# A change to a kernel

A Trainium2 kernel in raw Bass. Each change is traced through the code before it is run; then its result is given, and at the end why.

## The kernel

This version passes the check below. Parts that the changes do not touch are left out, as marked.

~~~python
from contextlib import ExitStack, contextmanager
import numpy as np
import concourse.bass as bass
from concourse import mybir
F32 = mybir.dt.float32
I32 = mybir.dt.int32
U16 = mybir.dt.uint16
BF16 = mybir.dt.bfloat16
ALU = mybir.AluOpType
ACT = mybir.ActivationFunctionType
AX = mybir.AxisListType
P = 128
D = 128
H = 4
C = D // H
# ... lines 16 to 18 left out
GR = G * P
META = ED + 2
MSG = D + H
ROW0 = MSG + H
ROW1 = D + 1
EPS = 1e-5
NEG = -3.0e38
# ... lines 26 to 38 left out
    for step in range(ways * start):
# ... lines 40 to 43 left out
    for step in range(ways * end, n + depth - 1):
# ... lines 45 to 48 left out
    def mark(self, ins):
        ins.then_inc(self.sem, 1)
        self.k += 1
    def wait(self):
        self.eng.wait_ge(self.sem, self.base + self.k)
    def step(self, ins):
        self.mark(ins)
        self.wait()
def build(nc, x, src, dst, ea, ln1g, ln1b, wq, bq, wk, bk, wv, bv, we, wskip, bskip, wbeta,
          ln2g, ln2b, w1, b1, w2, b2, wl, bl, out):
    N, E = x.shape[0], src.shape[0]
    NGN = -(-N // GR)
    NGE = -(-E // GR)
    TE, EP = NGE * G, NGE * GR
    HI = N // P + 1
    RB = max(r for r in range(1, P + 1) if TE % r == 0)
    NB = TE // RB
    HB = -(-HI // P)
    assert N >= 3 * GR and NGE >= 4 and E % 16 == 0 and N < 65536 and TE <= 512 and HI <= 512
# ... lines 68 to 77 left out
    through_d = dram("through_d", [TE])
# ... lines 79 to 83 left out
    node_row_d = dram("node_row_d", [HI * P], I32)
    dinv_d = dram("dinv_d", [HI * P])
    with ExitStack() as top:
# ... lines 87 to 101 left out
        ident = sb("ident", [P, P])
        tri = sb("tri", [P, P])
        ones = sb("ones", [P, P])
        src_col = sb("src_col", [P, TE], I32)
        dst_col = sb("dst_col", [P, TE], I32)
        lohi = sb("lohi", [P, TE, 2])
        meta = sb("meta", [P, TE, META])
# ... lines 109 to 111 left out
        deg = sb("deg", [P, HI])
# ... lines 113 to 131 left out
        headmap = sb("headmap", [H, D])
        fix_at = sb("fix_at", [RB, NB], I32)
        through = sb("through", [P, TE])
        node_row = sb("node_row", [P, NGN, G], I32)
        dinv = sb("dinv", [P, NGN, G])
        with phase() as (ctx, t, s):
# ... lines 138 to 154 left out
            lohi_i = t("lohi_i", [P, TE, 2], I32)
# ... lines 156 to 174 left out
            thr_set, rows_set = s("thr_set"), s("rows_set")
# ... lines 176 to 300 left out
            with block:
                @block.sync
                def _(sp):
                    nodes_a_sync(sp)
                    sp.wait_ge(rows_set, 3)
# ... lines 306 to 311 left out
                    sp.dma_start(through[:], through_d.unsqueeze(0).broadcast_to([P, TE])).then_inc(thr_in, 16)
# ... lines 313 to 331 left out
                def _(pool):
                    chain = Chain(pool, pool_step)
                    g = nc.gpsimd
                    chain.mark(g.memset(ident[:], 0.0))
# ... lines 336 to 339 left out
                    chain.mark(g.affine_select(out=ident[:], in_=ident[:], compare_op=ALU.not_equal, fill=1.0, base=0,
# ... lines 341 to 350 left out
                def _(dve):
# ... lines 352 to 364 left out
                    v.tensor_copy(d16[:], dstf[:, :, 1:P + 1]).then_inc(rows_set, 1)
# ... lines 366 to 370 left out
                    v.tensor_scalar(pf[:], pf[:], NEG, None, ALU.mult).then_inc(rows_set, 1)
                    v.tensor_scalar(pb[:], pb[:], NEG, None, ALU.mult).then_inc(rows_set, 1)
# ... lines 373 to 415 left out
                    chain.step(v.tensor_tensor(wb_row[:], wb[:, 1, :], wb[:, 2, :], ALU.subtract))
# ... lines 417 to 430 left out
                def _(pe):
# ... lines 432 to 434 left out
                    for b in range(NB):
                        if b >= 2:
                            pe.wait_ge(cols_copied, b - 1)
                        t_.transpose(pbank[b % 2][:, 0:RB], srcf[:, b, :], ident[0:RB, 0:RB])
                        t_.transpose(pbank[b % 2][:, P:P + RB], dstf[:, b, 1:P + 1], ident[0:RB, 0:RB]).then_inc(cols_t, 1)
                    for b in range(NB):
                        if b >= 2:
                            pe.wait_ge(ea_copied, b - 1)
                        for j in range(ED):
                            last = t_.transpose(pbank[2 + b % 2][:, j * P:j * P + RB],
                                                eaw[:, b, :].rearrange("r (e j) -> r e j", j=ED)[:, :, j], ident[0:RB, 0:RB])
# ... lines 446 to 449 left out
                    t_.transpose(pbank[7][0:ED, 0:D], rawe[:], ident[:]).then_inc(we_t, 1)
                    for n in range(8):
                        last = t_.transpose(pbank[4 + n // 4][:, n % 4 * D:(n % 4 + 1) * D], raw[:, n, :], ident[:])
# ... lines 453 to 455 left out
                    for n in range(4):
                        last = t_.transpose(pbank[0][:, n * D:(n + 1) * D], raw2[:, n * D:(n + 1) * D], ident[:])
                    last.then_inc(w_t, 1)
                    t_.transpose(pbank[1][:, 0:D], raw[:, 8, :], ident[:]).then_inc(w_t, 1)
# ... lines 460 to 466 left out
        with phase() as (ctx, t, s):
# ... lines 468 to 475 left out
            alpha = t("alpha", [P, 2, G, H])
            v_sb = t("v_sb", [P, 2, G, D])
            penf_sb, penb_sb = t("penf_sb", [G * H, 2, P]), t("penb_sb", [G * H, 2, P])
            dst_sb = t("dst_sb", [P, 2, GR], U16)
            run_max, seg_max = t("run_max", [G * H, P]), t("seg_max", [G * H, P])
            below, weight = t("below", [G * H, P]), t("weight", [G * H, P])
            msgs = t("msgs", [P, 2, G, MSG])
            same = t("same", [P, 2, G, P])
            is_lo, is_hi = t("is_lo", [P, 2, G, P], BF16), t("is_hi", [P, 2, G, HI], BF16)
# ... lines 485 to 488 left out
            p_alpha, p_back, p_ea = p_small[0:G * H, 0:P], p_small[:, P:P + 2 * G * H], p_small[0:G * META, 256:256 + P]
            gathered = [[s(f"gathered{a}{b}") for b in range(4)] for a in range(2)]
            dst_in, pen_in, stored = ([s(f"{n}{a}") for a in range(2)] for n in ("e0_dst_in", "e0_pen_in", "e0_stored"))
            turned, z_copied, projected, valued, q_ready, scored, v_copied = (s(n) for n in ("turned", "z_copied", "projected", "valued", "q_ready", "scored", "v_copied"))
# ... lines 493 to 501 left out
            with block:
                @block.gpsimd
                def _(pool):
                    def gather(g, slot, use):
# ... lines 506 to 509 left out
                        for u in range(4):
                            at_least(pool, turned, 4 * g + u - 7)
# ... lines 512 to 520 left out
                def _(sp):
                    def half(new, old):
                        if new:
# ... lines 524 to 529 left out
                            for to, of in ((penf_sb, pen_f), (penb_sb, pen_b)):
                                rows = of[bass.ds(g * GR, GR)].rearrange("(t e) -> t e", t=G).unsqueeze(1).broadcast_to([G, H, P])
# ... lines 532 to 542 left out
                def _(pe):
                    t_ = nc.tensor
                    def turn_ea(g, slot, use):
# ... lines 546 to 548 left out
                        t_.transpose(p_ea, metag[:, slot].rearrange("p t j -> p (t j)"), ident[:]).then_inc(ea_turned, 1)
                    def turn(g, slot, use, u):
                        pe.wait_ge(gathered[slot][u], 64 * (use + 1))
                        at_least(pe, z_copied, 4 * g + u - 1)
                        for j, z in enumerate((zs, zd)):
                            for k in range(2):
                                last = t_.transpose(p_tr[u % 2][:, (2 * j + k) * P:(2 * j + k + 1) * P], z[:, slot, 2 * u + k], ident[:])
                        last.then_inc(turned, 1)
# ... lines 557 to 572 left out
                    def count(g, slot, use, u):
                        pe.wait_ge(counted, 4 * g + u + 1)
                        for k in (2 * u, 2 * u + 1):
                            first = isinstance(g, int) and g == 0 and k == 0
                            final = isinstance(g, int) and g == NGE - 1 and k == G - 1
                            last = t_.matmul(p_deg[:, 0:HI], is_lo[:, slot, k], is_hi[:, slot, k], start=first, stop=final)
# ... lines 579 to 585 left out
                    def half(new, old):
# ... lines 587 to 589 left out
                        if old:
                            pe.wait_ge(alpha_ready, old[0] + 1)
                            pe.wait_ge(ea_ready, old[0] + (2 if new else 1))
                            t_.transpose(p_alpha, alpha[:, old[1]].rearrange("p t h -> p (t h)"), ident[:]).then_inc(alpha_turned, 1)
# ... lines 594 to 596 left out
                        if old:
# ... lines 598 to 600 left out
                            t_.transpose(p_back[:, 0:G * H], weight[:], ident[0:G * H, 0:G * H])
                            t_.transpose(p_back[:, G * H:2 * G * H], seg_max[:], ident[0:G * H, 0:G * H]).then_inc(back_turned, 1)
# ... lines 603 to 623 left out
                def _(act):
                    a = nc.scalar
                    def copy_z(g, slot, use, u):
                        act.wait_ge(turned, 4 * g + u + 1)
# ... lines 628 to 636 left out
                    def half(new, old):
# ... lines 638 to 650 left out
                        if old:
                            act.wait_ge(back_turned, g + 1)
                            at_least(act, summed, 4 * (g - 1))
                            a.activation(msgs[:, slot, :, D:MSG], p_back[:, 0:G * H].rearrange("p (t h) -> p t h", t=G), ACT.Copy).then_inc(weights_ready, 1)
                            at_least(act, stored[slot], 16 * use)
                            a.activation(rows_sb[:, slot, :, MSG:ROW0], p_back[:, G * H:2 * G * H].rearrange("p (t h) -> p t h", t=G), ACT.Copy).then_inc(weights_ready, 1)
# ... lines 657 to 674 left out
                def _(dve):
                    v = nc.vector
                    def score(g, slot, use, u):
# ... lines 678 to 684 left out
                        last = v.tensor_reduce(alpha[:, slot, 2 * u:2 * u + 2].rearrange("p t h -> p (t h)"),
                                               prod[:].rearrange("p t (h c) -> p (t h) c", h=H), AX.X, ALU.add)
                        last.then_inc(alpha_ready if u == 3 else prod_ready, 1)
                    def compare(g, slot, use, u):
# ... lines 689 to 695 left out
                        for k in (2 * u, 2 * u + 1):
                            v.tensor_scalar(is_lo[:, slot, k], iota16[:, 0:P], lohig[:, slot, k, 0:1], None, ALU.is_equal)
                            last = v.tensor_scalar(is_hi[:, slot, k], iota16[:, 0:HI], lohig[:, slot, k, 1:2], None, ALU.is_equal)
                        last.then_inc(counted, 1)
                    def message(g, slot, use, u):
# ... lines 701 to 703 left out
                        w = msgs[:, slot, 2 * u:2 * u + 2, D:MSG].unsqueeze(3).broadcast_to([P, 2, H, C])
                        v.tensor_tensor(msgs[:, slot, 2 * u:2 * u + 2, 0:D].rearrange("p t (h c) -> p t h c", h=H),
                                        v_sb[:, slot, 2 * u:2 * u + 2].rearrange("p t (h c) -> p t h c", h=H), w, ALU.mult).then_inc(msg_ready, 1)
                    def scan(g, slot, use):
                        dve.wait_ge(alpha_turned, g + 1)
                        dve.wait_ge(pen_in[slot], 32 * (use + 1))
                        at_least(dve, weighted, g)
                        at_least(dve, back_turned, g)
                        v.tensor_tensor_scan(run_max[:], penf_sb[:, slot], p_alpha, NEG, ALU.add, ALU.max).then_inc(scanned, 1)
                        dve.wait_ge(scanned, 3 * g + 1)
                        v.tensor_tensor_scan(seg_max[:, ::-1], penb_sb[:, slot, ::-1], run_max[:, ::-1], NEG, ALU.add, ALU.max).then_inc(scanned, 1)
                        dve.wait_ge(scanned, 3 * g + 2)
                        v.tensor_tensor(below[:], p_alpha, seg_max[:], ALU.subtract).then_inc(scanned, 1)
                    def half(new, old):
                        if new:
                            g, slot, use = new
                            at_least(dve, ea_turned, g - 1)
                            v.tensor_copy(metag[:, slot], meta[:, bass.ds(g * G, G)]).then_inc(meta_ready, 1)
                            v.tensor_copy(lohig[:, slot], lohi[:, bass.ds(g * G, G)]).then_inc(meta_ready, 1)
                        if old:
                            scan(*old)
                            dve.wait_ge(meta_ready, 2 * old[0] + 2)
                            compare(*old, 0)
                        for u in range(4):
                            if new:
                                score(*new, u)
                            if old:
                                message(*old, u)
                                if u < 3:
                                    compare(*old, u + 1)
                    v.memset(wea1[:], 0.0).then_inc(zeroed, 1)
                    v.memset(wea[:], 0.0).then_inc(zeroed, 1)
                    chain = Chain(dve, e0_step)
                    chain.mark(v.memset(ones3[:], 1.0))
                    for row, n, parts, times in ((b2_row[:], D, b2_parts, 4), (bsk_row[0:3, :], D + 1, bsk_parts, 2)):
                        chain.step(v.tensor_copy(part1[:, 0:n], row))
                        chain.step(v.tensor_tensor(rest[:, 0:n], row, part1[:, 0:n], ALU.subtract))
                        chain.step(v.tensor_copy(part2[:, 0:n], rest[:, 0:n]))
                        chain.step(v.tensor_tensor(rest[:, 0:n], rest[:, 0:n], part2[:, 0:n], ALU.subtract))
                        chain.step(v.tensor_copy(part3[:, 0:n], rest[:, 0:n]))
                        chain.step(v.tensor_scalar(mixed3[:, 0:n], part1[:, 0:n], ident[0:3, 0:1], None, ALU.mult))
                        chain.step(v.scalar_tensor_tensor(mixed3[:, 0:n], part2[:, 0:n], ident[0:3, 1:2], mixed3[:, 0:n], ALU.mult, ALU.add))
                        chain.step(v.scalar_tensor_tensor(mixed3[:, 0:n], part3[:, 0:n], ident[0:3, 2:3], mixed3[:, 0:n], ALU.mult, ALU.add))
                        for j in range(times):
                            chain.mark(v.tensor_copy(parts[:, j * n:(j + 1) * n], mixed3[:, 0:n]))
                        chain.wait()
                    pipeline(dve, NGE, 2, half)
                    dve.wait_ge(deg_done, 4 * NGE)
                    v.tensor_copy(deg[:], p_deg[:, 0:HI]).then_inc(prod_ready, 1)
                    dve.wait_ge(prod_ready, 3 * NGE + 1)
        with phase() as (ctx, t, s):
            pbank = [ctx.enter_context(nc.psum_tensor(f"pm{n}", [P, 512], F32)) for n in range(8)]
            first_r, last_r = t("first_r", [RB, NB, ROW0]), t("last_r", [RB, NB, ROW0])
            before_r, joined = t("before_r", [RB, NB, ROW0]), t("joined", [RB, NB, ROW0])
            cum, tot = t("cum", [P, HI]), t("tot", [P, HI])
            none, row_f, dinv_f = t("none", [P, HI]), t("row_f", [P, HI]), t("dinv_f", [P, HI])
            deg1, root, some = t("deg1", [P, HI]), t("root", [P, HI]), t("some", [P, HI])
            row_i, dinv_r = t("row_i", [P, HB, P], I32), t("dinv_r", [P, HB, P])
            msg_t, den_t, max_t = t("msg_t", [D, TE]), t("den_t", [H, TE]), t("max_t", [H, TE])
            stop4, decay, gain = t("stop4", [H, TE]), t("decay", [H, TE]), t("gain", [H, TE])
            msg_c, den_c, max_c = t("msg_c", [D, TE + 1]), t("den_c", [H, TE + 1]), t("max_c", [H, TE + 1])
            top_m, wf, wb_ = t("top_m", [RB, NB, H]), t("wf", [RB, NB, H]), t("wb_", [RB, NB, H])
            part = t("part", [RB, NB, MSG])
            ends_in, tables_out, tables_in, fixed = s("m_ends_in"), s("m_tables_out"), s("m_tables_in"), s("m_fixed")
            pe_t, act_x, dve_s, powed = s("m_pe"), s("m_act"), s("m_dve"), s("m_powed")
            deg_ready, cum_ready, rows_t, rows_set = s("deg_ready"), s("cum_ready"), s("rows_t"), s("m_rows_set")
            turned, copied, exps_in, expanded, back, joined_s = s("m_turned"), s("m_copied"), s("exps_in"), s("expanded"), s("m_back"), s("m_joined")
            chained, floats = s("chained"), s("m_floats")
# ... lines 772 to 777 stand in the diff
                def _(sp):
                    ends = rows0[0:EP, :].rearrange("(b r e) c -> r b e c", b=NB, r=RB)
                    sp.dma_start(first_r[:], ends[:, :, 0, :]).then_inc(ends_in, 16)
                    sp.dma_start(last_r[:], ends[:, :, P - 1, :]).then_inc(ends_in, 16)
                    sp.wait_ge(rows_set, HB)
                    for b in range(HB):
                        n = min(P, HI - b * P)
                        for table, rows in ((node_row_d, row_i), (dinv_d, dinv_r)):
                            sp.dma_start(table[b * P * P:(b * P + n) * P].rearrange("(h l) -> h l", l=P), rows[0:n, b, :]).then_inc(tables_out, 16)
                    sp.wait_ge(tables_out, 32 * HB)
                    load_table(sp, node_row_d, node_row)
                    sp.wait_ge(tables_in, 64)
                @block.gpsimd
                def _(pool):
                    pool.wait_ge(joined_s, 1)
                    for b in range(NB):
                        pool.indirect_dma_start(out=rows0, out_offset=bass.IndirectOffsetOnAxis(ap=fix_at[:, b:b + 1], axis=0),
                                                in_=joined[:, b, :], in_offset=None, bounds_check=EP - 1, oob_is_err=False).then_inc(fixed, 16)
                    pool.wait_ge(fixed, 16 * NB)
                @block.tensor
                def _(pe):
                    t_ = nc.tensor
                    t_.matmul(pbank[0][:, 0:HI], tri[:], deg[:], start=True, stop=True)
                    t_.matmul(pbank[1][:, 0:HI], ones[:], deg[:], start=True, stop=True).then_inc(pe_t, 1)
                    pe.wait_ge(ends_in, 32)
                    for b in range(NB):
                        cols = slice(b * RB, (b + 1) * RB)
                        t_.transpose(pbank[2][:, cols], last_r[:, b, 0:D], ident[0:RB, 0:RB])
# ... lines 806 to 821 stand in the diff
                        at = b % 3 * ROW0
                        o = pbank[b // 3][0:RB, :]
                        t_.transpose(o[:, at:at + D], msg_c[:, cols], ident[:])
                        t_.transpose(o[:, at + D:at + MSG], den_c[:, cols], ident[0:H, 0:H])
                        last = t_.transpose(o[:, at + MSG:at + ROW0], max_c[:, cols], ident[0:H, 0:H])
                    last.then_inc(back, 1)
                @block.scalar
                def _(act):
# ... lines 830 to 843 stand in the diff
                    chain = Chain(dve, dve_s)
# ... lines 845 to 850 stand in the diff
                    chain.step(v.tensor_tensor(tot[:], tot[:], pbank[1][:, 0:HI], ALU.subtract))
                    chain.step(v.tensor_tensor(cum[:], tot[:], pbank[0][:, 0:HI], ALU.add))
                    chain.step(v.scalar_tensor_tensor(cum[:], cum[:], -1.0, some[:], ALU.add, ALU.mult))
                    v.tensor_tensor(cum[:], cum[:], none[:], ALU.add).then_inc(floats, 1)
                    dve.wait_ge(powed, 1)
                    chain.step(v.reciprocal(row_f[:], root[:]))
                    chain.step(v.tensor_tensor(root[:], row_f[:], row_f[:], ALU.mult))
# ... lines 858 to 881 stand in the diff
                    dve.wait_ge(exps_in, 2)
                    chain.wait()
                    v.tensor_tensor_scan(den_c[:, 1:TE + 1], decay[:], den_t[:], 0.0, ALU.mult, ALU.add).then_inc(chained, 1)
# ... lines 885 to 890 stand in the diff
                        chain.mark(v.tensor_copy(before_r[:, b, :], pbank[b // 3][0:RB, at:at + ROW0]))
                    chain.wait()
                    chain.step(v.tensor_tensor(top_m[:], first_r[:, :, MSG:ROW0], before_r[:, :, MSG:ROW0], ALU.max))
                    chain.mark(v.tensor_copy(joined[:, :, MSG:ROW0], top_m[:]))
                    v.tensor_tensor(wf[:], first_r[:, :, MSG:ROW0], top_m[:], ALU.subtract).then_inc(copied, 1)
                    v.tensor_tensor(wb_[:], before_r[:, :, MSG:ROW0], top_m[:], ALU.subtract).then_inc(copied, 1)
                    dve.wait_ge(act_x, 4)
                    for o, rows, w in ((joined, first_r, wf), (part, before_r, wb_)):
                        chain.mark(v.tensor_tensor(o[:, :, D:MSG], rows[:, :, D:MSG], w[:], ALU.mult))
                        for b in range(NB):
                            chain.mark(v.tensor_tensor(o[:, b, 0:D].rearrange("r (h c) -> r h c", h=H), rows[:, b, 0:D].rearrange("r (h c) -> r h c", h=H),
                                                       w[:, b, :].unsqueeze(2).broadcast_to([RB, H, C]), ALU.mult))
                    chain.wait()
                    v.tensor_tensor(joined[:, :, 0:MSG], joined[:, :, 0:MSG], part[:], ALU.add).then_inc(joined_s, 1)
        with phase() as (ctx, t, s):
            ps = lambda name: ctx.enter_context(nc.psum_tensor(name, [P, 512], F32))
            WAYS = 4
            x_sb = t("xb", [P, WAYS, G, D])
            agg = t("agg", [P, 2, G, ROW0])
            at_n = t("at_n", [P, 2, G], I32)
            norm = t("normb", [P, 2, 4, G])
            h_sb, z_sb = t("hb", [P, 2, G, D]), t("zb", [P, G, D])
            z_t = t("ztb", [P, 2, 4, P])
            den, recip, wa_sum = t("den", [P, G, H]), t("recip", [P, G, H]), t("wa_sum", [P, 2, G])
            attn, hat, wa_prod = t("attn", [P, 2, G, D]), t("hat", [P, 2, G, D]), t("wa_prod", [P, G, D])
            diff = t("diff", [P, G, D])
            logit, gate_e, gate_1, gate = t("logit", [P, G]), t("gate_e", [P, G]), t("gate_1", [P, G]), t("gate", [P, G])
            x_l = t("x_l", [P, 2, G, D])
            six2, mv2, var2 = t("six2", [P, G, 6]), t("mv2", [P, G, 2]), t("var2", [P, G])
            six3, mv3, var3 = t("six3", [P, G, 6]), t("mv3", [P, G, 2]), t("var3", [P, G])
            norm2 = t("norm2", [P, 2, 2, G])
            norm3 = t("norm3", [P, 2, 5, G])
            z2, z2_t = t("z2", [P, G, D]), t("z2_t", [P, 2, 4, P])
            act1 = t("act1", [P, 2, 4, 4 * P])
            x_xl = t("x_xl", [P, 2, G, D])
            x1_sb, h2_sb = t("x1b", [P, 2, G, D]), t("h2b", [P, 2, G, ROW1])
            p_zt, p_z2t = ps("p_zt"), ps("p_z2t")
            p_skip = [ps("p_skip0"), ps("p_skip1")]
            p_f1 = [ps("p_f10"), ps("p_f11")]
            p_f2 = [ps("p_f20"), ps("p_f21")]
            S = {n: s("b_" + n) for n in (
                "at_ready tab_ready h_ready z_ready zt_turned zt_copied skipped skip_ready recips attn_ready "
                "wa_ready gate_exp hat_ready xxl_ready xl_ready bn2 var2 rstd2 norm2_ready "
                "gates norm3s z2_ready z2_turned z2_copied f1_done f1_copied f2_done y_ready bn3 var3 rstd3 norm3_ready h2_ready").split()}
            x_in = [s(f"b_x_in{a}") for a in range(WAYS)]
            agg_in, x1_out, h2_out = ([s(f"b_{n}{a}") for a in range(2)] for n in ("agg_in", "x1_out", "h2_out"))
            def flow(eng, half):
                def split(*groups):
                    half(*[(v[0], v[1] % 2, 2 * v[2] + v[1] // 2, v[1], v[2]) if v else None for v in groups])
                pipeline(eng, NGN, 6, split, WAYS)
            block = nc.Block()
            with block:
                @block.sync
                def _(sp):
                    def half(load, prep, gating, mlp, ending, last):
                        if load:
                            g, slot, use, x_slot, x_use = load
                            at_least(sp, S["xxl_ready"], g - WAYS + 1)
# ... lines 949 to 971 left out
                def _(pool):
# ... lines 973 to 976 left out
                    def half(load, prep, gating, mlp, ending, last):
# ... lines 978 to 985 left out
                        if mlp:
                            g, slot, use, x_slot, x_use = mlp
                            pool.wait_ge(S["xl_ready"], g + 1)
                            at_least(pool, S["y_ready"], 2 * (g - 1))
                            nc.gpsimd.tensor_tensor(x_xl[:, slot], x_sb[:, x_slot], x_l[:, slot], ALU.add).then_inc(S["xxl_ready"], 1)
                        if prep:
                            g, slot, use, *_ = prep
                            pool.wait_ge(S["attn_ready"], g + 1)
                            pool.wait_ge(S["h_ready"], 2 * g + 2)
                            at_least(pool, S["xl_ready"], g - 1)
                            nc.gpsimd.tensor_tensor(hat[:, slot], attn[:, slot], h_sb[:, slot], ALU.add).then_inc(S["hat_ready"], 1)
                        if gating:
                            g, slot, use, *_ = gating
                            pool.wait_ge(S["var2"], g + 1)
                            at_least(pool, S["z2_ready"], 2 * (g - 1))
                            nc.gpsimd.tensor_tensor(norm2[:, slot, 0], var2[:], half_neg[:, 0:G], ALU.pow).then_inc(S["rstd2"], 1)
                        if ending:
                            g, slot, use, *_ = ending
                            pool.wait_ge(S["var3"], g + 1)
                            at_least(pool, S["h2_ready"], g - 1)
                            nc.gpsimd.tensor_tensor(norm3[:, slot, 0], var3[:], half_neg[:, 0:G], ALU.pow).then_inc(S["rstd3"], 1)
                    flow(pool, half)
                @block.tensor
                def _(pe):
                    t_ = nc.tensor
                    def turn_z2(g, slot, q):
                        pe.wait_ge(S["z2_ready"], 2 * g + q + 1)
                        at_least(pe, S["z2_copied"], 2 * g + q)
                        for k in range(4):
                            last = t_.transpose(p_z2t[:, k * P:(k + 1) * P], z2[:, 4 * q + k], ident[:])
                        last.then_inc(S["z2_turned"], 1)
                    def turn_z(g, slot, q):
                        pe.wait_ge(S["z_ready"], 2 * g + q + 1)
                        at_least(pe, S["zt_copied"], 2 * g + q)
                        for k in range(4):
                            last = t_.transpose(p_zt[:, k * P:(k + 1) * P], z_sb[:, 4 * q + k], ident[:])
                        last.then_inc(S["zt_turned"], 1)
                    def skips(g, u):
                        pe.wait_ge(S["zt_copied"], 2 * g + u // 2 + 1)
                        at_least(pe, S["skip_ready"], 4 * g + u - 1)
                        hold(pe, held)
                        t_.matmul(p_skip[u % 2][:, 0:2 * (D + 1)], ones3[:], bsk_parts[:], start=True, stop=False)
                        for k in range(2):
                            last = t_.matmul(p_skip[u % 2][:, k * (D + 1):(k + 1) * (D + 1)], z_t[:, u // 2, 2 * (u % 2) + k], wsk_t[:], start=False, stop=(k == 1))
                        last.then_inc(S["skipped"], 1)
                    def up(g, q, chunks):
                        pe.wait_ge(S["z2_copied"], 2 * g + q + 1)
                        for c in chunks:
                            at_least(pe, S["f1_copied"], 8 * g + 4 * q + c - 1)
                            t_.matmul(p_f1[c % 2][:, :], w1_t[:, c * P:(c + 1) * P], z2_t[:, q].rearrange("p a b -> p (a b)"),
                                      start=True, stop=True).then_inc(S["f1_done"], 1)
                    def down(g, q):
                        at_least(pe, S["y_ready"], 2 * (g - 1) + q + 1)
                        pe.wait_ge(S["f1_copied"], 8 * g + 4 * q + 4)
                        hold(pe, held)
                        t_.matmul(p_f2[q][:, :], ones3[:], b2_parts[:], start=True, stop=False)
                        for k in range(4):
                            for c in range(4):
                                last = t_.matmul(p_f2[q][:, k * D:(k + 1) * D], act1[:, q, c, k * P:(k + 1) * P], w2_t[:, c], start=False, stop=(k == 3 and c == 3))
                        last.then_inc(S["f2_done"], 1)
# ... lines 1046 to 1060 stand in the diff
                        if prep:
                            turn_z(prep[0], prep[1], 0)
                        if mlp:
                            down(mlp[0], 1)
                        if prep:
                            turn_z(prep[0], prep[1], 1)
                    flow(pe, half)
                @block.scalar
                def _(act):
                    a = nc.scalar
                    def h_of(g, slot, use, x_slot, x_use, q):
                        if q == 0:
                            act.wait_ge(x_in[x_slot], 16 * (x_use + 1))
                            act.wait_ge(S["tab_ready"], g + 1)
                            at_least(act, S["hat_ready"], g - 1)
                            at_least(act, S["z_ready"], 2 * (g - 1))
                        for k in range(4 * q, 4 * q + 4):
                            last = a.activation(h_sb[:, slot, k], x_sb[:, x_slot, k], ACT.Relu, bias=norm[:, slot, 1, k:k + 1], scale=norm[:, slot, 0, k:k + 1])
                        last.then_inc(S["h_ready"], 1)
                    def z2_of(g, slot, q):
                        act.wait_ge(S["norm2_ready"], g + 1)
                        at_least(act, S["z2_turned"], 2 * (g - 1) + q + 1)
                        for k in range(4 * q, 4 * q + 4):
                            last = a.activation(z2[:, k], x_l[:, slot, k], ACT.Identity, bias=norm2[:, slot, 1, k:k + 1], scale=norm2[:, slot, 0, k:k + 1])
                        last.then_inc(S["z2_ready"], 1)
                    def copy_z2(g, q):
                        act.wait_ge(S["z2_turned"], 2 * g + q + 1)
                        at_least(act, S["f1_done"], 8 * (g - 1) + 4 * q + 4)
                        a.activation(z2_t[:, q].rearrange("p a b -> p (a b)"), p_z2t[:, :], ACT.Copy).then_inc(S["z2_copied"], 1)
                    def copy_z(g, q):
                        act.wait_ge(S["zt_turned"], 2 * g + q + 1)
                        at_least(act, S["skipped"], 4 * (g - 1) + 2 * q + 2)
                        a.activation(z_t[:, q].rearrange("p a b -> p (a b)"), p_zt[:, :], ACT.Copy).then_inc(S["zt_copied"], 1)
                    def relus(g, q, chunks):
                        at_least(act, S["f2_done"], 2 * (g - 1) + q + 1)
                        for c in chunks:
                            act.wait_ge(S["f1_done"], 8 * g + 4 * q + c + 1)
                            a.activation(act1[:, q, c], p_f1[c % 2][:, :], ACT.Relu, bias=b1_col[:, c:c + 1]).then_inc(S["f1_copied"], 1)
                    def half(load, prep, gating, mlp, ending, last):
                        if mlp:
                            copy_z2(mlp[0], 0)
                            z2_of(mlp[0], mlp[1], 1)
                        if gating:
                            act.wait_ge(S["skip_ready"], 4 * gating[0] + 4)
                            a.activation(gate_e[:], logit[:], ACT.Exp, scale=-1.0).then_inc(S["gate_exp"], 1)
                        if mlp:
                            relus(mlp[0], 0, (0, 1))
                            copy_z2(mlp[0], 1)
                            relus(mlp[0], 0, (2, 3))
                        if mlp:
                            relus(mlp[0], 1, range(4))
                        if last:
                            g, slot, use, *_ = last
                            act.wait_ge(S["norm3_ready"], g + 1)
                            at_least(act, h2_out[slot], 16 * use)
                            for k in range(G):
                                a.activation(h2_sb[:, slot, k, 0:D], x1_sb[:, slot, k], ACT.Relu, bias=norm3[:, slot, 3, k:k + 1], scale=norm3[:, slot, 2, k:k + 1])
                            a.activation(h2_sb[:, slot, :, D], norm3[:, slot, 4], ACT.Copy).then_inc(S["h2_ready"], 1)
                        if prep:
                            copy_z(prep[0], 0)
                        if gating:
                            z2_of(gating[0], gating[1], 0)
# ... lines 1123 to 1129 left out
                def _(dve):
                    v = nc.vector
                    def half(load, prep, gating, mlp, ending, last):
# ... lines 1133 to 1144 left out
                        if gating:
                            g, slot, use, *_ = gating
                            dve.wait_ge(S["wa_ready"], 2 * g + 2)
                            for u in range(4):
                                dve.wait_ge(S["skipped"], 4 * g + u + 1)
                                both = p_skip[u % 2][:, 0:2 * (D + 1)].rearrange("p (t c) -> p t c", t=2)
                                v.tensor_tensor(diff[:, 2 * u:2 * u + 2], both[:, :, 0:D], attn[:, slot, 2 * u:2 * u + 2], ALU.subtract)
                                v.tensor_tensor(logit[:, 2 * u:2 * u + 2], both[:, :, D], wa_sum[:, slot, 2 * u:2 * u + 2], ALU.add).then_inc(S["skip_ready"], 1)
                        if prep:
# ... lines 1154 to 1159 left out
                            v.tensor_tensor(attn[:, slot].rearrange("p t (h c) -> p t h c", h=H), agg[:, slot, :, 0:D].rearrange("p t (h c) -> p t h c", h=H),
                                            recip[:].unsqueeze(3).broadcast_to([P, G, H, C]), ALU.mult).then_inc(S["attn_ready"], 1)
                        if gating:
                            g, slot, use, *_ = gating
# ... lines 1164 to 1199 left out
                        if gating:
                            g, slot, use, *_ = gating
# ... lines 1202 to 1216 left out
                        if ending:
# ... lines 1218 to 1221 left out
                            v.tensor_copy(norm3[:, slot, 4], dinv[:, bass.ds(g, 1)].rearrange("p a t -> p (a t)")).then_inc(S["norm3s"], 1)
# ... lines 1223 to 1304 left out
        with phase() as (ctx, t, s):
            pbank = [ctx.enter_context(nc.psum_tensor(f"pn{n}", [P, 512], F32)) for n in range(4)]
            first_r, last_r, joined = t("first1", [RB, NB, ROW1]), t("last1", [RB, NB, ROW1]), t("joined1", [RB, NB, ROW1])
            sum_t, one_t = t("sum_t", [D, TE]), t("one_t", [1, TE])
            sum_c, one_c = t("sum_c", [D, TE + 1]), t("one_c", [1, TE + 1])
            ends_in, turned, copied, chained, back, joined_s, fixed = (s("n_" + n) for n in ("ends_in", "turned", "copied", "chained", "back", "joined", "fixed"))
            block = nc.Block()
            with block:
# ... lines 1313 to 1318 left out
                def _(pe):
                    t_ = nc.tensor
                    pe.wait_ge(ends_in, 32)
                    for b in range(NB):
                        cols = slice(b * RB, (b + 1) * RB)
                        t_.transpose(pbank[0][:, cols], last_r[:, b, 0:D], ident[0:RB, 0:RB])
                        last = t_.transpose(pbank[1][0:1, cols], last_r[:, b, D:ROW1], ident[0:RB, 0:RB])
                    last.then_inc(turned, 1)
                    pe.wait_ge(chained, 2)
                    for b in range(NB):
                        cols, at = slice(b * RB, (b + 1) * RB), b % 3 * ROW1
                        t_.transpose(pbank[2 + b // 3][0:RB, at:at + D], sum_c[:, cols], ident[:])
                        last = t_.transpose(pbank[2 + b // 3][0:RB, at + D:at + ROW1], one_c[:, cols], ident[0:1, 0:1])
                    last.then_inc(back, 1)
                @block.vector
                def _(dve):
                    v = nc.vector
                    dve.wait_ge(turned, 1)
                    v.memset(sum_c[:, 0:1], 0.0)
                    v.memset(one_c[:, 0:1], 0.0)
                    v.tensor_copy(sum_t[:], pbank[0][:, 0:TE])
                    v.tensor_copy(one_t[:], pbank[1][0:1, 0:TE]).then_inc(copied, 1)
                    dve.wait_ge(copied, 1)
                    v.tensor_tensor_scan(sum_c[:, 1:TE + 1], through[:], sum_t[:], 0.0, ALU.mult, ALU.add).then_inc(chained, 1)
                    v.tensor_tensor_scan(one_c[:, 1:TE + 1], through[0:1, :], one_t[:], 0.0, ALU.mult, ALU.add).then_inc(chained, 1)
# ... lines 1344 to 1355 left out
        with phase() as (ctx, t, s):
# ... lines 1357 to 1367 left out
            S = {n: s("c_" + n) for n in (
                "at_ready tab_ready h2_ready mixed_ready hb_ready base_ready turned copied multiplied total_ready leaky_ready out_ready").split()}
# ... lines 1370 to 1372 left out
            with block:
# ... lines 1374 to 1406 left out
                def _(act):
                    a = nc.scalar
                    def half(ahead, new):
# ... lines 1410 to 1418 left out
                        if new:
                            g, slot, use = new
                            for q in range(2):
                                act.wait_ge(S["turned"], 2 * g + q + 1)
                                at_least(act, S["multiplied"], 2 * (g - 1) + q + 1)
                                a.activation(m_t[:, q].rearrange("p a b -> p (a b)"), p_mt[q][:, :], ACT.Copy).then_inc(S["copied"], 1)
                    pipeline(act, NGN, 2, half, WAYS)
                @block.tensor
                def _(pe):
                    t_ = nc.tensor
                    def half(new):
                        g, slot, use = new
                        pe.wait_ge(S["mixed_ready"], g + 1)
                        for q in range(2):
                            at_least(pe, S["copied"], 2 * (g - 1) + q + 1)
                            for k in range(4):
                                last = t_.transpose(p_mt[q][:, k * P:(k + 1) * P], mixed[:, 4 * q + k], ident[:])
                            last.then_inc(S["turned"], 1)
                        for q in range(2):
                            pe.wait_ge(S["copied"], 2 * g + q + 1)
# ... lines 1439 to 1444 left out
                def _(dve):
                    v = nc.vector
                    def half(ahead, new, old):
                        if ahead:
# ... lines 1449 to 1452 left out
                            v.tensor_copy(dinv_g[:, slot], dinv[:, bass.ds(g, 1)].rearrange("p a t -> p (a t)")).then_inc(S["tab_ready"], 1)
                        if new:
# ... lines 1455 to 1457 left out
                            at_least(dve, S["turned"], 2 * g)
# ... lines 1459 to 1496 left out
~~~

## The check

Each version is built for the chip and then run in the instruction-level simulator with its race detector on. The run must end, and the outputs must be finite and agree with the reference within bounds. A version can fail by a data race, a semaphore race, a deadlock, NaN or inf, wrong values, a read of memory that it has not written, or a refusal by the build. The simulator fills memory that was never written with NaN and refuses most reads of bytes that still belong to an earlier tile.

## Change 1, to the kernel above

~~~diff
--- before.py
+++ after.py
@@ -772,6 +772,8 @@
             def load_table(eng, table, cols):
                 eng.dma_start(cols[:, 0:NGN - 1, :], table[0:(NGN - 1) * GR].rearrange("(g p t) -> p g t", p=P, t=G)).then_inc(tables_in, 16)
                 eng.dma_start(cols[:, NGN - 1, :], table[N - GR:N].rearrange("(p t) -> p t", t=G)).then_inc(tables_in, 16)
+            def turned_rows(b):
+                return pbank[5 if b < 2 else 0][:, b % 2 * 2 * P:(b % 2 + 1) * 2 * P]
             block = nc.Block()
             with block:
                 @block.sync
@@ -806,16 +808,15 @@
                         t_.transpose(pbank[3][0:H, cols], last_r[:, b, D:MSG], ident[0:RB, 0:RB])
                         last = t_.transpose(pbank[4][0:H, cols], last_r[:, b, MSG:ROW0], ident[0:RB, 0:RB])
                     last.then_inc(turned, 1)
-                    for b in range(HB):
-                        n = min(P, HI - b * P)
-                        pe.wait_ge(floats, 2)
-                        if b:
-                            pe.wait_ge(rows_set, b)
-                        t_.transpose(pbank[5][0:n, 0:P], cum[:, b * P:b * P + n], ident[:])
-                        t_.transpose(pbank[5][0:n, P:2 * P], dinv_f[:, b * P:b * P + n], ident[:]).then_inc(rows_t, 1)
                     pe.wait_ge(exps_in, 2)
                     t_.matmul(pbank[6][:, 0:TE], headmap[:], decay[:], start=True, stop=True)
                     t_.matmul(pbank[7][:, 0:TE], headmap[:], gain[:], start=True, stop=True).then_inc(expanded, 1)
+                    pe.wait_ge(floats, 2)
+                    for b in range(HB):
+                        n = min(P, HI - b * P)
+                        t_.transpose(turned_rows(b)[0:n, 0:P], cum[:, b * P:b * P + n], ident[:])
+                        last = t_.transpose(turned_rows(b)[0:n, P:2 * P], dinv_f[:, b * P:b * P + n], ident[:])
+                    last.then_inc(rows_t, 1)
                     pe.wait_ge(chained, 2)
                     for b in range(NB):
                         cols = slice(b * RB, (b + 1) * RB)
@@ -830,14 +831,14 @@
                     a = nc.scalar
                     act.wait_ge(deg_ready, 1)
                     a.activation(root[:], deg1[:], ACT.Sqrt).then_inc(powed, 1)
-                    act.wait_ge(tables_out, 32 * HB)
-                    load_table(act, dinv_d, dinv)
                     act.wait_ge(copied, 2)
                     a.activation(decay[:], decay[:], ACT.Exp, scale=SCALE).then_inc(act_x, 1)
                     a.activation(gain[:], gain[:], ACT.Exp, scale=SCALE).then_inc(act_x, 1)
                     act.wait_ge(copied, 4)
                     a.activation(wf[:], wf[:], ACT.Exp, scale=SCALE).then_inc(act_x, 1)
                     a.activation(wb_[:], wb_[:], ACT.Exp, scale=SCALE).then_inc(act_x, 1)
+                    act.wait_ge(tables_out, 32 * HB)
+                    load_table(act, dinv_d, dinv)
                 @block.vector
                 def _(dve):
                     v = nc.vector
@@ -845,6 +846,19 @@
                     v.tensor_scalar(deg1[:], deg[:], 1.0, None, ALU.max).then_inc(deg_ready, 1)
                     chain.mark(v.tensor_scalar(some[:], deg[:], 0.5, None, ALU.is_gt))
                     chain.mark(v.tensor_scalar(none[:], deg[:], 0.5, float(EP), ALU.is_lt, ALU.mult))
+                    dve.wait_ge(turned, 1)
+                    chain.mark(v.tensor_copy(msg_t[:], pbank[2][:, 0:TE]))
+                    chain.mark(v.tensor_copy(den_t[:], pbank[3][0:H, 0:TE]))
+                    chain.mark(v.tensor_copy(max_t[:], pbank[4][0:H, 0:TE]))
+                    chain.mark(v.memset(msg_c[:, 0:1], 0.0))
+                    chain.mark(v.memset(den_c[:, 0:1], 0.0))
+                    chain.mark(v.memset(max_c[:, 0:1], 0.0))
+                    chain.step(v.tensor_scalar(stop4[:], through[0:H, :], -1.0, -NEG, ALU.add, ALU.mult))
+                    chain.step(v.tensor_tensor_scan(max_c[:, 1:TE + 1], stop4[:], max_t[:], NEG, ALU.add, ALU.max))
+                    chain.mark(v.tensor_tensor(gain[:], max_t[:], max_c[:, 1:TE + 1], ALU.subtract))
+                    chain.step(v.tensor_tensor(decay[:], max_c[:, 0:TE], max_c[:, 1:TE + 1], ALU.subtract))
+                    v.tensor_scalar(decay[:], decay[:], 0.0, None, ALU.min).then_inc(copied, 1)
+                    v.tensor_scalar(gain[:], gain[:], 0.0, None, ALU.min).then_inc(copied, 1)
                     dve.wait_ge(pe_t, 1)
                     chain.step(v.memset(dinv_f[:], 0.0))
                     chain.step(v.tensor_tensor_scan(tot[:], dinv_f[:], pbank[1][:, 0:HI], 0.0, ALU.add, ALU.add))
@@ -858,24 +872,6 @@
                     chain.step(v.scalar_tensor_tensor(root[:], root[:], -0.5, deg1[:], ALU.mult, ALU.mult))
                     chain.step(v.scalar_tensor_tensor(root[:], root[:], 1.5, row_f[:], ALU.add, ALU.mult))
                     v.tensor_tensor(dinv_f[:], root[:], some[:], ALU.mult).then_inc(floats, 1)
-                    for b in range(HB):
-                        n = min(P, HI - b * P)
-                        dve.wait_ge(rows_t, b + 1)
-                        v.tensor_copy(row_i[0:n, b, :], pbank[5][0:n, 0:P])
-                        v.tensor_copy(dinv_r[0:n, b, :], pbank[5][0:n, P:2 * P]).then_inc(rows_set, 1)
-                    dve.wait_ge(turned, 1)
-                    chain.mark(v.tensor_copy(msg_t[:], pbank[2][:, 0:TE]))
-                    chain.mark(v.tensor_copy(den_t[:], pbank[3][0:H, 0:TE]))
-                    chain.mark(v.tensor_copy(max_t[:], pbank[4][0:H, 0:TE]))
-                    chain.mark(v.memset(msg_c[:, 0:1], 0.0))
-                    chain.mark(v.memset(den_c[:, 0:1], 0.0))
-                    chain.mark(v.memset(max_c[:, 0:1], 0.0))
-                    chain.step(v.tensor_scalar(stop4[:], through[0:H, :], -1.0, -NEG, ALU.add, ALU.mult))
-                    chain.step(v.tensor_tensor_scan(max_c[:, 1:TE + 1], stop4[:], max_t[:], NEG, ALU.add, ALU.max))
-                    chain.mark(v.tensor_tensor(gain[:], max_t[:], max_c[:, 1:TE + 1], ALU.subtract))
-                    chain.step(v.tensor_tensor(decay[:], max_c[:, 0:TE], max_c[:, 1:TE + 1], ALU.subtract))
-                    v.tensor_scalar(decay[:], decay[:], 0.0, None, ALU.min).then_inc(copied, 1)
-                    v.tensor_scalar(gain[:], gain[:], 0.0, None, ALU.min).then_inc(copied, 1)
                     dve.wait_ge(act_x, 2)
                     chain.mark(v.tensor_tensor(den_t[:], den_t[:], gain[:], ALU.mult))
                     v.tensor_tensor(decay[:], decay[:], through[0:H, :], ALU.mult).then_inc(exps_in, 2)
@@ -885,6 +881,11 @@
                     dve.wait_ge(expanded, 1)
                     chain.step(v.tensor_tensor(msg_t[:], msg_t[:], pbank[7][:, 0:TE], ALU.mult))
                     v.tensor_tensor_scan(msg_c[:, 1:TE + 1], pbank[6][:, 0:TE], msg_t[:], 0.0, ALU.mult, ALU.add).then_inc(chained, 1)
+                    dve.wait_ge(rows_t, 1)
+                    for b in range(HB):
+                        n = min(P, HI - b * P)
+                        v.tensor_copy(row_i[0:n, b, :], turned_rows(b)[0:n, 0:P])
+                        v.tensor_copy(dinv_r[0:n, b, :], turned_rows(b)[0:n, P:2 * P]).then_inc(rows_set, 1)
                     dve.wait_ge(back, 1)
                     for b in range(NB):
                         at = b % 3 * ROW0
@@ -1046,15 +1047,19 @@
                     def half(load, prep, gating, mlp, ending, last):
                         if gating:
                             skips(gating[0], 0)
-                            skips(gating[0], 1)
                         if mlp:
                             turn_z2(mlp[0], mlp[1], 0)
                         if gating:
+                            skips(gating[0], 1)
+                        if mlp:
+                            up(mlp[0], 0, (0, 1))
+                        if gating:
                             skips(gating[0], 2)
+                        if mlp:
+                            turn_z2(mlp[0], mlp[1], 1)
+                        if gating:
                             skips(gating[0], 3)
                         if mlp:
-                            up(mlp[0], 0, (0, 1))
-                            turn_z2(mlp[0], mlp[1], 1)
                             up(mlp[0], 0, (2, 3))
                             up(mlp[0], 1, range(4))
                             down(mlp[0], 0)
~~~

### Trace

1. Hunks in order.
- `turned_rows(b)`: names a 256-column half of `pbank[5]` for b 0 and 1, and of `pbank[0]` for b 2 and 3.
- PE, middle phase: `headmap` matmuls (banks 6, 7) now precede the row transposes; `rows_t` rises once instead of HB times; the wait on `rows_set` goes.
- ACT: the `dinv` load moves after the four Exps.
- DVE: the block from `turned` to `copied` 2 moves before `pe_t`; the copies into `row_i` and `dinv_r` move after the `msg_c` scan.
- PE, node phase: `skips` 1, 2, 3 are interleaved with `turn_z2` and `up(…, (0, 1))`.

2. Shapes of `turned_rows`. b=0 gives bank 5 columns 0:256, b=1 gives 256:512, b=2 gives bank 0 columns 0:256, b=3 gives 256:512. HI <= 512 gives HB <= 4, so no fifth block. Each [n, 128] fp32 transpose stays inside one bank of 512 fp32 columns, as the Trainium skill's PSUM page requires. Slicing an AP again is also what `p_back[:, 0:G * H]` does. Legal operands.

3. Was the removed `pe.wait_ge(rows_set, b)` needed? It protected bank 5 columns 0:256, rewritten for every b. Now each b has its own columns and DVE reads only after `rows_t` 1, put on the last transpose. The skill's TensorE page says matmuls complete in program order, so that one increment covers them all. For b=0 and 1 no PE write meets a DVE read.

4. Does b>=2 overwrite bank 0 while the `tri` product is still needed? Its reader is `chain.step(v.tensor_tensor(cum[:], tot[:], pbank[0][:, 0:HI], ALU.add))`; the step waits for completion before DVE reaches either `floats` increment. PE has `pe.wait_ge(floats, 2)`. Ordered.

5. Who writes bank 0 next? After `pe.wait_ge(chained, 2)` PE transposes into `o = pbank[b // 3][0:RB, :]`, bank 0 for b=0..2. `chained` reaches 2 at the `msg_c` scan; DVE's reads of `turned_rows` follow that scan. For HB 1 or 2 these reads are of bank 5 and the writes go to bank 0 (and 1 for NB 4 to 6): different banks, no conflict. For HB >= 3, DVE reads `pbank[0]` with nothing holding PE back. That needs HI > 256, so N >= 32768. The size of N is not printed; the assertions allow N < 65536 and TE <= 512, so E <= 65536. With at most 65536 edges, such an N would be a very sparse graph. A real hole in the general code, dependent on the input size. Bank 5 is reached by `b // 3` only if NB > 15; with TE=512, RB=128 and NB=4.

6. Deadlock in the middle phase. PE: two matmuls, `pe_t`, wait `ends_in` 32 (SP issues both first), transposes, `turned`. DVE: `deg_ready`, then `turned`, then `copied` 2. ACT: Sqrt and `powed` need only `deg_ready`, then `copied` 2, Exps, `act_x` 2. DVE: `pe_t`, `powed`, `floats` 2, `act_x` 2, `exps_in` 2. PE: `exps_in` 2, `expanded`, `floats` 2 already met, `rows_t` 1. DVE: the `den_c` scan, `expanded`, the `msg_c` scan, `rows_t`, `rows_set` HB. PE: `chained` 2, `back`. DVE: `back`, `copied` 4; ACT answers with `act_x` 4. No cycle.

7. The table tail. SP waits `rows_set` HB, stores 2·HB times (`tables_out` 32·HB), loads `node_row`. ACT reaches its `tables_out` wait after `copied` 4, which does not depend on the table. Its two loads bring `tables_in` to 64, which SP awaits. The four full increments all count, so order between queues is immaterial. `dinv` therefore lands before the phase's block ends.

8. Values and hazards in the moved DVE block. `max_t`, `through` and the memsets are marked; the step on `stop4` waits for all of them before the `max_c` scan. `gain` is marked, then the `decay` step waits on both before the clamps. ACT's Exps wait `copied` 2, and DVE touches `decay` or `gain` again only after `act_x` 2. The block shares no buffer with `some`, `none`, `tot`, `cum`, `root` or `dinv_f`. The marks on `some` and `none` are awaited by the next step. `msg_t` and `den_t` have no earlier reader. PE's reads of `cum` and `dinv_f` come after `floats` 2, the last writes of both.

9. Node phase, gating g=1 and mlp g'=0. PE: `skips` 0, `turn_z2` q=0 needs `z2_ready` 1, set by ACT at the previous half. `skips` 1 needs `skip_ready` 4. `up` c=0 and 1 need `z2_copied` 1 and `f1_copied` thresholds -1 and 0. ACT begins the half with `copy_z2(…, 0)`, before its wait for `skip_ready` 8. Then `skips` 2 (`skip_ready` 5), `turn_z2` q=1: `z2_ready` 2 comes from `z2_of(mlp, 1)`, also before that ACT wait, and `z2_copied` 1 is met. `skips` 3 needs `skip_ready` 6. DVE then gives `skip_ready` 8, ACT goes on to `relus`, and `up` c=2 gets `f1_copied` 1. No cycle.

10. A middle trip, g=5, g'=4: `up` c=0 needs `f1_copied` 31, c=1 needs 32; the previous half's eight relus of g'=3 give 32. In the drain, mlp without gating leaves the PE order turn, up, turn, up as before. In the fill, gating alone runs `skips` 0 to 3 in order.

11. Could an interleaved matmul break an accumulation? Each `skips` call opens and closes its group within the call, in `p_skip[u % 2]`; `up` uses `p_f1` and `turn_z2` uses `p_z2t`, other banks. `start=True` clears bits of its own bank only. `hold(pe, held)` is a left-out helper, called inside `skips` as before. The zs and z2 reads keep their waits. Closed.

12. Weighing. Synchronisation, order and values close for HB <= 2. The riskiest new access is DVE's read through `turned_rows` beside PE's back transposes; `pbank[5 if b < 2 else 0]` separates the banks for N < 32768. Only a larger N would make a race on bank 0. The edge cap makes the smaller N more likely, so a pass is forecast, with the bank 0 race as the alternative.

Verdict before the run: it passes the check (chance of passing: 80 in 100).

### Result

The version failed with a data race.

~~~text
PsumBankConflict: PSUM bank conflict (core 0): DVE READ(pm0) and the earlier PE WRITE(pm0) both use PSUM bank 0, partitions 0-31, and nothing orders them: the earlier instruction is PE instruction #3799 and engine DVE is only synchronized with PE instructions through #3792.
Prior Instruction I-4167 :  PE Matmult out=[dt.float32@pm0_set+272:[[512, 98], [1, 128]]] in=[dt.float32@ident_set:[[128, 128], [1, 128]], dt.float32@msg_c_set+196:[[393, 128], [1, 98]]] start_tensor_calc=True stop_tensor_calc=True is_transpose=True tile_size=(128, 128) tile_position=(0, 0) 
Current Instruction I-4244 : DVE TensorCopy out=[dt.int32@row_i_set+256:[[512, 128], [1, 128]]] in=[dt.float32@pm0_set:[[512, 128], [1, 128]]] 
~~~

## Trying a fix

Step 5 found this. DVE's copy to `row_i_set+256` is b=2 reading `pm0`; PE's write at `pm0_set+272` is the back transpose for b=2 (272 = 2·ROW0). `turned_rows` must name a bank that is free by `floats` 2 and outside the back transposes: bank 4.

~~~diff
--- before.py
+++ after.py
@@ -774,5 +774,5 @@
                 eng.dma_start(cols[:, NGN - 1, :], table[N - GR:N].rearrange("(p t) -> p t", t=G)).then_inc(tables_in, 16)
             def turned_rows(b):
-                return pbank[5 if b < 2 else 0][:, b % 2 * 2 * P:(b % 2 + 1) * 2 * P]
+                return pbank[5 if b < 2 else 4][:, b % 2 * 2 * P:(b % 2 + 1) * 2 * P]
             block = nc.Block()
             with block:
~~~

Bank 4's only earlier reader, the `max_t` copy, is awaited by the `stop4` step, well before `floats` 2 lets PE write the row transposes. The shapes in the message give TE = 392, RB = 98 and NB = 4, so the back transposes use only banks 0 and 1. No count changes and no space is added. What remains is a second fault in the node-phase interleaving that this one hid; a pass is likely. Chance of passing: 90 in 100.

The patched version passed the check.

The run confirms that bank 4 removes the bank conflict, and no second fault showed; the patched version was not run on a chip. The patch cures the fault and gives up no part of the change or its overlap. The node-phase interleaving was run only together with the rest. By the printed loops G is likely 8, so TE is a multiple of 8 and NB is at most 4, and the back transposes stay off bank 4.

## Why change 1 failed

The rule comes from the Trainium skill's PSUM page: accesses by two engines to one bank and quadrant at the same time collide, even on disjoint columns. A chip could be harmed too: a collision error if the two overlap in time, and wrong table data. In the original kernel, bank 5 and the copies before the `msg_c` scan protected these reads.

The trace in hindsight. Step 5 found the exact race: "For HB >= 3, DVE reads `pbank[0]` with nothing holding PE back." Step 12 then dismissed it with "The edge cap makes the smaller N more likely". No printed line supports that. An edge cap of 65536 leaves room for N of 32768 and above, and the assertions `N < 65536` and `HI <= 512` admit HB 4. The branch `5 if b < 2 else 0` matters only for b of 2 or more, and a second bank named for that case points to inputs that reach it. The row step of 512 in the message gives HB 4, so HI is at least 385 and N at least 49152.

The size itself is not printed, so step 5 could not be certain, but an unprotected read in reachable code deserved more weight than a guess about graph density. Step 11 is loose: it speaks of "zs" reads, while that buffer belongs to the earlier edge phase; the node phase has `z_sb`. Step 8 is loose too: it lists `through` among the marked writes, but no instruction of this block writes it; it is loaded in the first phase. Of the deciding steps, 4 and 6 hold: the `tri` product is read in time, and the middle phase has no cycle.

To carry over. When a change parks data in a PSUM bank that a later matmul or transpose reuses in the same quadrants, check that the writer waits on a signal given after the parked data is read, and do it for every loop index that the assertions admit instead of guessing at the input size.
